# A change to a kernel

A Trainium2 kernel in raw Bass. Each change is traced through the code before it is run; then its result is given, and at the end why.

## The inputs

The reference program's inputs, by name, type and shape:

~~~text
L0_attn_x: float32 [8, 1024, 128]
L0_attn_time_maa_k: float32 [1, 1, 128]
L0_attn_time_maa_v: float32 [1, 1, 128]
L0_attn_time_maa_r: float32 [1, 1, 128]
L0_attn_time_maa_g: float32 [1, 1, 128]
L0_attn_time_decay: float32 [16, 1]
L0_attn_time_faaaa: float32 [16, 1]
L0_attn_Wr: float32 [128, 128]
L0_attn_Wk: float32 [128, 128]
L0_attn_Wv: float32 [128, 128]
L0_attn_Wg: float32 [128, 128]
L0_attn_Wo: float32 [128, 128]
L0_attn_ln_w: float32 [128]
L0_attn_ln_b: float32 [128]
L0_ffn_Wfc_s: float32 [128, 512]
L0_ffn_bfc_s: float32 [512]
L0_ffn_Wproj_s: float32 [512, 128]
L0_ffn_bproj_s: float32 [128]
L0_ffn_Wr: float32 [128, 8]
L0_ffn_Wfc: float32 [8, 128, 512]
L0_ffn_bfc: float32 [8, 512]
L0_ffn_Wproj: float32 [8, 512, 128]
L0_ffn_bproj: float32 [8, 128]
~~~

## The kernel

This version passes the check below. Parts that the changes do not touch are left out, as marked.

~~~python
import concourse.bass as bass
from concourse import mybir
from contextlib import ExitStack
F32 = mybir.dt.float32
F16 = mybir.dt.float16
U32 = mybir.dt.uint32
ALU = mybir.AluOpType
ACT = mybir.ActivationFunctionType
AX = mybir.AxisListType
B, T, C = 8, 1024, 128
H, N = 16, 8
P = 128
TOK = 512
Q = TOK // P
TILES = B * T // TOK
PAIRS = TILES // 2
E = 8
EXP = E + 1
HID = 512
J = HID // P
EPS_LN = 1e-5
EPS_GN = 1e-5 * 64
W_SCALE = 2.0 ** 8
X_SCALE = 2.0 ** 8
H_SCALE = 2.0 ** 6
FC_DESCALE = 1.0 / (W_SCALE * X_SCALE)
PROJ_DESCALE = 1.0 / (H_SCALE * W_SCALE)
NEWTON = 3
GUESS = 0x5F3759DF
R_, K_, V_, G_, O_ = range(5)
NB_BFC = EXP * J
NB = NB_BFC + 6
MAA_K, MAA_V, MAA_R, MAA_G, LN_W, LN_B = range(NB_BFC, NB)
RS = 4
CH = 512
def is_int(t):
    return isinstance(t, int)
def build(nc, x, maa_k, maa_v, maa_r, maa_g, decay, faaaa, wr, wk, wv, wg, wo, ln_w, ln_b,
          wfc_s, bfc_s, wproj_s, bproj_s, w_router, wfc, bfc, wproj, bproj, out):
    ctx = ExitStack()
    with ctx:
        def sb(name, shape, dt=F32):
            return ctx.enter_context(nc.sbuf_tensor(name, shape, dt))
        def sem(name):
            return ctx.enter_context(nc.semaphore(name))
# ... lines 46 to 49 left out
        wt = sb("wt", [P, 5, C])
        wvrep = sb("wvrep", [P, N, P])
# ... lines 52 to 59 left out
        wrt = sb("wrt", [P, E])
        wrt_hi = sb("wrt_hi", [P, E], F16)
        wrt_lo = sb("wrt_lo", [P, E], F16)
# ... lines 63 to 66 left out
        WORK = 16400
        work = sb("work", [P, WORK])
        cut_at = [0]
        def cut(n, dt=F32):
            words = n if dt == F32 else n // 2
            a = cut_at[0]
            cut_at[0] += words
            assert cut_at[0] <= WORK, cut_at
            v = work[:, a:a + words]
            return v if dt == F32 else v.bitcast(dt)
        xn = cut(TOK)
        xT = [cut(TOK + 1) for _ in range(2)]
        cut_at[0] += cut_at[0] % 2
        xx = cut(TOK)
        xmix_v = [cut(TOK) for _ in range(2)]
        xmix_k, xmix_r, xmix_g = (cut(TOK) for _ in range(3))
        kch = [cut(TOK) for _ in range(2)]
        rch = [cut(TOK) for _ in range(2)]
        kv = [cut(TOK) for _ in range(2)]
        S_AT = cut_at[0]
# ... lines 87 to 90 left out
        S = [cut(TOK + 2) for _ in range(N)]
# ... lines 92 to 102 left out
        A_END = cut_at[0]
# ... lines 104 to 120 left out
        xh = [cut(TOK, F16) for _ in range(2)]
        xl = [cut(TOK, F16) for _ in range(2)]
        h32 = [cut(TOK) for _ in range(J)]
        hh = [[cut(TOK, F16) for _ in range(J)] for _ in range(2)]
        hl = [[cut(TOK, F16) for _ in range(J)] for _ in range(2)]
# ... lines 126 to 154 left out
        bank = [ctx.enter_context(nc.psum_tensor(f"bank{i}", [P, 512], F32)) for i in range(8)]
# ... lines 156 to 161 left out
            "b_xst b_xmv b_xve b_xrs b_xn2 b_xn2T b_xh b_xl b_lg b_mx b_lgd b_ex b_se b_rse b_pr b_top b_tix "
            "b_s2 b_r2 b_g2 b_eq b_gate b_gT b_g9 b_bias b_acc "
            "b_fc b_gelu b_hi b_lo b_proj b_comb f_st f_mv f_ve f_rs f_dd f_ob").split()}
        bkA, bkB, bkC, bkD = bank[0:4]
        bkV, bkY = bank[4:6], bank[6:8]
        bkF, bkP, bkX, bkZ = bank[0:4], bank[4:6], bank[6], bank[7]
        def tile_of(res, t):
            return res[:, bass.ts(t, TOK)]
        def chunk_of(res, t, q):
            return res[:, bass.ds(t * TOK + q * P, P)]
        def w_hi(i):
            return wexp[:, i * CH:i * CH + CH // 2].bitcast(F16)
        def w_lo(i):
            return wexp[:, i * CH + CH // 2:(i + 1) * CH].bitcast(F16)
        def w_stage(i):
            return wexp[:, (i + 1) * CH:(i + 2) * CH]
        def wait_past(eng, name, value):
            if not isinstance(value, int) or value > 0:
                eng.wait_ge(s[name], value)
        def wait_apart(eng, name, value):
            if not isinstance(value, int):
                eng.to_reg(value)
            eng.wait_ge(s["const"], 1)
            eng.wait_ge(s[name], value)
        block = ctx.enter_context(nc.Block())
        @block.sync
        def _(sp):
# ... lines 189 to 198 left out
            sp.dma_start(wrt[:, :], w_router).then_inc(s["params_in"], 16)
            sp.dma_start(bprow[0:E, :], bproj).then_inc(s["params_in"], 16)
            sp.dma_start(bprow[E:EXP, :], bproj_s.rearrange("(a c) -> a c", a=1)).then_inc(s["params_in"], 16)
            xv = x.rearrange("b (k p) c -> p b k c", p=P)
            xd = xres[:, :].rearrange("p (b k c) -> p b k c", b=B, c=C)
            sp.dma_start(xd[:, 0, :, :], xv[:, 0, :, :]).then_inc(s["x_first_in"], 16)
            for b in range(1, B):
                sp.dma_start(xd[:, b, :, :], xv[:, b, :, :]).then_inc(s["x_second_in" if b == 1 else "x_rest_in"], 16)
            for e in range(EXP):
                sp.dma_start(w_stage(e), wfc[e] if e < E else wfc_s).then_inc(s["wexp_in"], 16)
            for e in range(EXP):
                src = wproj[e] if e < E else wproj_s
                sp.dma_start(w_stage(EXP + e).rearrange("p (j c) -> p j c", c=C),
                             src.rearrange("(j p) c -> p j c", p=P)).then_inc(s["wexp_in"], 16)
            with sp.Fori(0, PAIRS) as i:
                for half in range(2):
                    sp.wait_ge(s["f_ob"], 2 * i + half + 1)
                    sp.dma_start(out[bass.ds(i, 1), half * TOK:(half + 1) * TOK, :]
                                 .rearrange("b (k p) c -> p (b k) c", p=P),
                                 ob.rearrange("p (k c) -> p k c", c=C)).then_inc(s["out_done"], 16)
            sp.wait_ge(s["out_done"], 16 * TILES)
        N_PARAMS = 16 * (5 + 2 + 4 + 2 + 3 + 2)
        @block.gpsimd
        def _(pool):
# ... lines 223 to 249 left out
            def a_rstd(t, par):
                wait_past(pool, "a_xn", Q * t)
                rsqrt(variance(amv[par]), ave, ars, EPS_LN, "a_mv", Q * t + Q, "a_ve", "a_rstd", t)
                pool.tensor_scalar(anm, amv[par].rearrange("p (q two) -> p q two", two=2)[:, :, 0], -1.0, 0.0,
                                   ALU.mult, ALU.add).then_inc(s["a_nm"], 1)
                pool.wait_ge(s["a_rstd"], t + 1)
                pool.wait_ge(s["a_nm"], t + 1)
                pool.tensor_tensor(anmr, anm, ars, ALU.mult).then_inc(s["a_nmr"], 1)
            def a_shift(t, par, pair):
                pool.wait_ge(s["a_xT"], t + 1)
                if par:
                    pool.wait_ge(s["a_edge"], pair + 1)
                pool.tensor_tensor(xx, xT[par][:, 0:TOK], xT[par][:, 1:TOK + 1], ALU.subtract).then_inc(s["a_xx"], 1)
            def a_rs(t, par, m):
                n = N * t + m
                pool.wait_ge(s["a_sel"], n + 1)
                if m == 0:
                    pool.wait_ge(s["a_r"], t + 1)
                pool.wait_ge(s["a_scan"], n + 1)
                pool.tensor_tensor(rS[m % RS], S[m][:, 0:TOK], rch[par], ALU.mult).then_inc(s["a_rs"], 1)
            def a_ruk(t, par):
                wait_past(pool, "a_rk_ps", t)
                pool.wait_ge(s["a_r"], t + 1)
                pool.wait_ge(s["a_uk"], t + 1)
                pool.tensor_tensor(ruk, uk, rch[par], ALU.mult).then_inc(s["a_ruk"], 1)
            def a_tile(pair, par):
                t = 2 * pair + par
                last, ending = (is_int(t) and v for v in (t == TILES - 1, t >= TILES - 2))
                for m in range(N):
                    if m == 7 and not last:
                        a_ruk(t + 1, 1 - par)
                    a_rs(t, par, m)
                    if m == 0 and not last:
                        a_shift(t + 1, 1 - par, pair)
                    if m == 3 and not ending:
                        a_rstd(t + 2, par)
            pool.wait_ge(s["const"], 7)
            a_rstd(0, 0)
            pool.wait_ge(s["xt0_zero"], 1)
            a_rstd(1, 1)
            a_shift(0, 0, 0)
            a_ruk(0, 0)
            a_tile(0, 0)
            a_tile(0, 1)
            with pool.Fori(1, PAIRS - 1) as i:
                a_tile(i, 0)
                a_tile(i, 1)
            a_tile(PAIRS - 1, 0)
            a_tile(PAIRS - 1, 1)
            def g_piece(u, e, up):
                if e == 2:
                    wait_apart(pool, "g_v", u + 1)
                    pool.tensor_scalar(gve, v64, 1.0 / N, EPS_GN, ALU.mult, ALU.add).then_inc(s["g_ve"], 1)
                    wait_apart(pool, "g_ve", u + 1)
                    pool.tensor_scalar(ghv, gve, -0.5, 0.0, ALU.mult, ALU.add).then_inc(s["g_hv"], 1)
                if 3 <= e < 3 + NEWTON:
                    n = 4 * NEWTON * u + 4 * (e - 3)
                    if e == 3:
                        pool.wait_ge(s["g_guess"], u + 1)
                        pool.wait_ge(s["g_hv"], u + 1)
                    else:
                        pool.wait_ge(s["g_newton"], n)
                    pool.tensor_tensor(gsq, grs, grs, ALU.mult).then_inc(s["g_newton"], 1)
                    pool.wait_ge(s["g_newton"], n + 1)
                    pool.tensor_tensor(gtm, gsq, ghv, ALU.mult).then_inc(s["g_newton"], 1)
                    wait_apart(pool, "g_newton", n + 2)
                    pool.tensor_scalar(gtf, gtm, 1.0, 1.5, ALU.mult, ALU.add).then_inc(s["g_newton"], 1)
                    pool.wait_ge(s["g_newton"], n + 3)
                    pool.tensor_tensor(grs, grs, gtf, ALU.mult).then_inc(s["g_newton"], 1)
                if e == 3 + NEWTON:
                    wait_past(pool, "b_ynT", u - 1)
                    pool.wait_ge(s["g_newton"], 4 * NEWTON * (u + 1))
                    pool.tensor_tensor(yn[up].rearrange("p (h m) -> p h m", m=N),
                                       yc.rearrange("p (h m) -> p h m", m=N),
                                       grs.unsqueeze(2).to_broadcast([P, Q * H, N]), ALU.mult).then_inc(s["g_yn"], 1)
# ... lines 325 to 346 left out
            def b_piece(u, e):
                if e == 2:
                    b_gate(u)
                if e == 3:
                    b_ors(u)
                if e == 4:
                    b_x1(u)
                if e == 5:
                    b_xrs(u)
# ... lines 356 to 360 left out
            def b_tile(t, tp):
                for e in range(EXP):
                    for j in range(J):
                        b_hi(t, EXP * t + e, j, (EXP * tp + e) % 2)
                    if not is_int(t) or t > 0:
                        f_piece(t - 1, e)
                    if not is_int(t) or t + 1 < TILES:
                        b_piece(t + 1, e)
                    if not is_int(t) or t + 2 < TILES:
                        g_piece(t + 2, e, tp)
            for u in range(2):
                for e in range(EXP):
                    g_piece(u, e, u)
            for e in range(EXP):
                b_piece(0, e)
            b_tile(0, 0)
            b_tile(1, 1)
            with pool.Fori(1, PAIRS - 1) as i:
                b_tile(2 * i, 0)
# ... lines 380 to 385 left out
        def _(act):
            def copy(o, i):
                return act.activation(o, i, ACT.Copy)
# ... lines 389 to 400 left out
            def a_xT(t, par):
                act.wait_ge(s["a_xT_ps"], t + 1)
                copy(xT[par][:, 1:TOK + 1], bkA[:, :]).then_inc(s["a_xT"], 1)
                if par:
                    wait_past(act, "a_xT", t)
                    copy(xT[1][:, 0:1], xT[0][:, TOK:TOK + 1]).then_inc(s["a_edge"], 1)
            def a_xn(t):
                wait_past(act, "a_xT_ps", t)
                act.wait_ge(s["a_nmr"], t + 1)
                for q in range(Q):
                    act.activation(xn[:, q * P:(q + 1) * P], chunk_of(xres, t, q), ACT.Identity,
                                   bias=anmr[:, q:q + 1], scale=ars[:, q:q + 1]).then_inc(s["a_xn"], 1)
            def a_k(t, par):
                act.wait_ge(s["a_k_ps"], t + 1)
                copy(kch[par], bkC[:, :]).then_inc(s["a_k"], 1)
                wait_past(act, "a_ruk", t)
                act.activation(uk, bkC[:, :], ACT.Copy, scale=ucol[:, 0:1]).then_inc(s["a_uk"], 1)
            def a_r(t, par):
                act.wait_ge(s["a_r_ps"], t + 1)
                copy(rch[par], bkB[:, :]).then_inc(s["a_r"], 1)
            def a_g(t):
                act.wait_ge(s["a_g_ps"], t + 1)
                act.activation(tile_of(gres, t), bkD[:, :], ACT.Gelu).then_inc(s["a_g"], 1)
            def a_rk(t):
                act.wait_ge(s["a_rk_ps"], t + 1)
                wait_past(act, "a_yu", t)
                copy(rk, bkB[:, 0:Q * H]).then_inc(s["a_rk"], 1)
            def a_yev(t, b):
                act.wait_ge(s["a_sel"], N * t + N // 2 * (b + 1) + RS)
                copy(ych[b], bkY[b][:, :]).then_inc(s["a_yev"], 1)
            def a_tile(t, par, first, last, ending):
                if not last:
                    a_xT(t + 1, 1 - par)
                a_rk(t)
                if not first:
                    a_yev(t - 1, 1)
                a_yev(t, 0)
                if not last:
                    a_k(t + 1, 1 - par)
                    a_r(t + 1, 1 - par)
                if not ending:
                    a_xn(t + 2)
                if not last:
                    a_g(t + 1)
            a_xn(0)
            act.wait_ge(s["setup_ev"], 8)
            a_xT(0, 0)
            a_k(0, 0)
            a_r(0, 0)
            a_g(0)
            a_xn(1)
            a_tile(0, 0, True, False, False)
            a_tile(1, 1, False, False, False)
            with act.Fori(1, PAIRS - 1) as i:
                a_tile(2 * i, 0, False, False, False)
                a_tile(2 * i + 1, 1, False, False, False)
            a_tile(TILES - 2, 0, False, False, True)
            a_tile(TILES - 1, 1, False, True, True)
            a_yev(TILES - 1, 1)
            act.wait_ge(s["wexp_in"], 16 * 2 * EXP)
            for i in range(2 * EXP):
                if i:
                    act.wait_ge(s["split_lo"], i)
                act.activation(w_hi(i), w_stage(i), ACT.Copy, scale=W_SCALE).then_inc(s["split_hi"], 1)
            def g_piece(u, e):
                if e == 1:
                    act.wait_ge(s["g_yc"], u + 1)
                    act.activation(sq, yc, ACT.Square).then_inc(s["g_sq"], 1)
            def b_piece(u, e, up):
                if e == 1:
                    act.wait_ge(s["b_ynT"], u + 1)
                    act.activation(zT, bkX[:, :], ACT.Identity, bias=pcol[:, LN_B:LN_B + 1],
                                   scale=pcol[:, LN_W:LN_W + 1]).then_inc(s["b_zT"], 1)
                if e == 6:
                    act.wait_ge(s["b_xn2T"], u + 1)
                    act.activation(xh[up], bkX[:, :], ACT.Copy, scale=X_SCALE).then_inc(s["b_xh"], 1)
                if e == 8:
                    act.wait_ge(s["b_lgd"], u + 1)
                    act.activation(ex, lg, ACT.Exp, scale=FC_DESCALE).then_inc(s["b_ex"], 1)
# ... lines 480 to 482 left out
            def b_bias(u, up):
                wait_past(act, "f_dd", Q * (u - 1))
                act.wait_ge(s["b_bias"], u + 1)
                copy(acc[up], bkZ[:, :]).then_inc(s["b_acc"], 1)
# ... lines 487 to 492 left out
            def b_tile(t, tp):
                for e in range(EXP):
                    if e == 0:
                        b_g9(t)
                    for j in range(J):
                        b_gelu(EXP * t + e, e, j)
                    if e == 0:
                        b_bias(t, tp)
                    if not is_int(t) or t + 1 < TILES:
                        b_piece(t + 1, e, 1 - tp)
                    if not is_int(t) or t + 2 < TILES:
                        g_piece(t + 2, e)
            for u in range(2):
                for e in range(EXP):
                    g_piece(u, e)
            for e in range(EXP):
                b_piece(0, e, 0)
            b_tile(0, 0)
            b_tile(1, 1)
            with act.Fori(1, PAIRS - 1) as i:
# ... lines 513 to 517 left out
        def _(dve):
# ... lines 519 to 525 left out
            def a_stats(t, par):
                wait_past(dve, "a_mv", Q * t)
                for q in range(Q):
                    dve.bn_stats(ast[:, 6 * q:6 * q + 6], chunk_of(xres, t, q)).then_inc(s["a_stats"], 1)
            def a_moments(t, par):
                wait_past(dve, "a_nmr", t - 1)
                wait_apart(dve, "a_stats", Q * t + Q)
                for q in range(Q):
                    dve.bn_aggr(amv[par][:, 2 * q:2 * q + 2], ast[:, 6 * q:6 * q + 6]).then_inc(s["a_mv"], 1)
            def a_mix(t, par, n, col):
                if n == 0:
                    dve.wait_ge(s["a_xx"], t + 1)
                if n:
                    wait_past(dve, ("a_k_ps", "a_r_ps", "a_g_ps")[n - 1], t)
                dve.scalar_tensor_tensor(out=(xmix_v[par], xmix_k, xmix_r, xmix_g)[n], in0=xx, scalar=pcol[:, col:col + 1],
                                         in1=xT[par][:, 1:TOK + 1], op0=ALU.mult, op1=ALU.add).then_inc(s["a_mix"], 1)
            MIX = (MAA_V, MAA_K, MAA_R, MAA_G)
            MIX_AT = (2, 3, 5, 6)
# ... lines 544 to 555 left out
            def a_scan(t, m):
                n = N * t + m
                dve.wait_ge(s["a_kv"], n + 1)
                dve.wait_ge(s["a_carry"], n + 1)
                dve.tensor_tensor_scan(S[m][:, 1:TOK + 1], wcol[:, 0:1].to_broadcast([P, TOK]), kv[m % 2],
                                       S[m][:, 0:1], ALU.mult, ALU.add).then_inc(s["a_scan"], 1)
            def a_yu(t):
                dve.wait_ge(s["a_vt"], t + 1)
                dve.wait_ge(s["a_rk"], t + 1)
                dve.tensor_tensor(tile_of(yres, t).rearrange("p (h m) -> p h m", m=N),
                                  bkA[:, :].rearrange("p (h m) -> p h m", m=N),
                                  rk.unsqueeze(2).to_broadcast([P, Q * H, N]), ALU.mult).then_inc(s["a_yu"], 1)
            def a_y(t):
                dve.wait_ge(s["a_yu"], t + 1)
                for b in range(2):
                    dve.wait_ge(s["a_yT"], 2 * t + b + 1)
                    y = tile_of(yres, t).rearrange("p (q h b g) -> p q h b g", h=H, b=2, g=4)[:, :, :, b, :]
                    ps = (bkC, bkD)[b][:, :].rearrange("p (q g h) -> p q h g", g=4, h=32)[:, :, 0:H, :]
                    dve.tensor_tensor(y, ps, y, ALU.add).then_inc(s["a_y"], 1)
            def a_tile(t, par):
                first, last, ending = (is_int(t) and v for v in (t == 0, t == TILES - 1, t >= TILES - 2))
                for m in range(N):
                    a_kv(t, par, m)
                    if m == 0 and not ending:
                        if is_int(t) and t == 0:
                            dve.wait_ge(s["x_second_in"], 16)
                        a_stats(t + 2, par)
                    if m == 1 and not ending:
                        a_moments(t + 2, par)
                    if m in MIX_AT and not last:
                        n = MIX_AT.index(m)
                        a_mix(t + 1, 1 - par, n, MIX[n])
                    if m == 4 and not first:
                        a_y(t - 1)
                    if m == 7:
                        a_yu(t)
                    a_scan(t, m)
            dve.wait_ge(s["x_first_in"], 16)
            a_stats(0, 0)
            a_moments(0, 0)
            a_stats(1, 1)
            a_moments(1, 1)
            dve.wait_ge(s["setup_ev"], 8)
            for m in range(N):
                src = wt[:, V_, :].rearrange("p (h m) -> p h m", m=N)[:, :, m:m + 1].to_broadcast([P, H, N])
                dve.tensor_copy(wvrep[:, m, :].rearrange("p (h n) -> p h n", n=N), src).then_inc(s["wvrep_done"], 1)
            dve.scalar_tensor_tensor(out=wrt_lo[:, :], in0=wrt[:, :], scalar=W_SCALE, in1=wrt_hi[:, :],
                                     op0=ALU.mult, op1=ALU.subtract).then_inc(s["wvrep_done"], 1)
            for n in range(4):
                a_mix(0, 0, n, MIX[n])
            dve.wait_ge(s["decay_r"], 2)
            a_tile(0, 0)
            a_tile(1, 1)
            dve.wait_ge(s["x_rest_in"], 16 * (B - 2))
            with dve.Fori(1, PAIRS - 1) as i:
                a_tile(2 * i, 0)
                a_tile(2 * i + 1, 1)
            a_tile(TILES - 2, 0)
            a_tile(TILES - 1, 1)
            a_y(TILES - 1)
            for i in range(2 * EXP):
                dve.wait_ge(s["split_hi"], i + 1)
                dve.scalar_tensor_tensor(out=w_lo(i), in0=w_stage(i), scalar=W_SCALE, in1=w_hi(i),
                                         op0=ALU.mult, op1=ALU.subtract).then_inc(s["split_lo"], 1)
            def stats(src, st, mv, s_st, s_mv, t):
                for q in range(Q):
                    dve.bn_stats(st[:, 6 * q:6 * q + 6], src(q)).then_inc(s[s_st], 1)
                wait_apart(dve, s_st, Q * t + Q)
                for q in range(Q):
                    dve.bn_aggr(mv[:, 2 * q:2 * q + 2], st[:, 6 * q:6 * q + 6]).then_inc(s[s_mv], 1)
            def normalise(dst, src, mv, rs, s_out):
                for q in range(Q):
                    sub_scale(dst[:, q * P:(q + 1) * P], src(q), mv[:, 2 * q:2 * q + 1],
                              rs[:, q:q + 1]).then_inc(s[s_out], 1)
# ... lines 630 to 633 left out
            def g_piece(u, e):
                y3 = tile_of(yres, u).rearrange("p (h m) -> p h m", m=N)
                if e == 0:
                    dve.tensor_reduce(s64, y3, AX.X, ALU.add).then_inc(s["g_s"], 1)
                    wait_past(dve, "g_yn", u)
                    dve.wait_ge(s["g_s"], u + 1)
                    dve.scalar_tensor_tensor(out=yc.rearrange("p (h m) -> p h m", m=N),
                                             in0=s64.unsqueeze(2).to_broadcast([P, Q * H, N]), scalar=-1.0 / N,
                                             in1=y3, op0=ALU.mult, op1=ALU.add).then_inc(s["g_yc"], 1)
                if e == 1:
                    dve.wait_ge(s["g_sq"], u + 1)
                    dve.tensor_reduce(v64, sq.rearrange("p (h m) -> p h m", m=N), AX.X, ALU.add).then_inc(s["g_v"], 1)
                if e == 2:
                    dve.wait_ge(s["g_ve"], u + 1)
                    dve.tensor_scalar(gshift, gve.bitcast(U32), 1, None, ALU.logical_shift_right)\
                       .then_inc(s["g_shift"], 1)
                    dve.wait_ge(s["g_shift"], u + 1)
                    dve.tensor_scalar(grs.bitcast(U32), gshift, -1.0, float(GUESS), ALU.mult, ALU.add)\
                       .then_inc(s["g_guess"], 1)
# ... lines 653 to 717 left out
            def b_lo(g, j, par):
                n = J * g + j
                dve.wait_ge(s["b_hi"], n + 1)
                dve.scalar_tensor_tensor(out=hl[par][j], in0=h32[j], scalar=H_SCALE, in1=hh[par][j],
                                         op0=ALU.mult, op1=ALU.subtract).then_inc(s["b_lo"], 1)
            def b_comb(t, g, e, tp, par):
                dve.wait_ge(s["b_proj"], g + 1 + 2)
                if e == 0:
                    dve.wait_ge(s["b_acc"], t + 1)
                for q in range(Q):
                    a = acc[tp][:, q * P:(q + 1) * P]
                    dve.wait_ge(s["b_comb"], Q * g + q + 1 - Q + 2 * Q)
                    dve.scalar_tensor_tensor(out=a, in0=bkP[par][:, q * P:(q + 1) * P],
                                             scalar=gates[tp][:, q, e:e + 1], in1=a,
                                             op0=ALU.mult, op1=ALU.add).then_inc(s["b_comb"], 1)
# ... lines 733 to 739 left out
            def b_tile(t, tp):
                for e in range(EXP):
                    g = EXP * t + e
                    par = (EXP * tp + e) % 2
                    for j in range(J):
                        b_lo(g, j, par)
                    if e:
                        b_comb(t, g - 1, e - 1, tp, 1 - par)
                    if not is_int(t) or t > 0:
                        if e == 0:
                            b_comb(t - 1, g - 1, EXP - 1, 1 - tp, 1 - par)
                            f_stats(t - 1, 1 - tp)
                        if e == 1:
                            f_norm(t - 1, 1 - tp)
                    if not is_int(t) or t + 1 < TILES:
                        b_piece(t + 1, e, 1 - tp)
                    if not is_int(t) or t + 2 < TILES:
                        g_piece(t + 2, e)
            for u in range(2):
                for e in range(EXP):
                    g_piece(u, e)
            for e in range(EXP):
                b_piece(0, e, 0)
            b_tile(0, 0)
            b_tile(1, 1)
            with dve.Fori(1, PAIRS - 1) as i:
# ... lines 766 to 773 left out
        def _(pe):
            def mm(o, lhsT, rhs, start=True, stop=True, **k):
                return pe.matmul(o, lhsT, rhs, start=start, stop=stop, **k)
# ... lines 777 to 784 left out
            def a_T(t):
                pe.wait_ge(s["a_xn"], Q * t + Q)
                wait_past(pe, "a_yu", t - 1)
                for q in range(Q):
                    i = pe.transpose(bkA[:, q * P:(q + 1) * P], xn[:, q * P:(q + 1) * P], ident[:, :])
                i.then_inc(s["a_xT_ps"], 1)
            def a_k(t):
                pe.wait_ge(s["a_mix"], 4 * t + 2)
                wait_past(pe, "a_y", 2 * t - 2)
                mm(bkC[:, :], wt[:, K_, :], xmix_k).then_inc(s["a_k_ps"], 1)
            def a_r(t):
                pe.wait_ge(s["a_mix"], 4 * t + 3)
                wait_past(pe, "a_rk", t)
                mm(bkB[:, :], wt[:, R_, :], xmix_r).then_inc(s["a_r_ps"], 1)
            def a_g(t):
                pe.wait_ge(s["a_mix"], 4 * t + 4)
                mm(bkD[:, :], wt[:, G_, :], xmix_g).then_inc(s["a_g_ps"], 1)
            def a_vrep(t, par, m, lead):
                if not lead:
                    pe.wait_ge(s["a_kv"], N * t + m - 1)
                mm(bkV[m % 2][:, :], wvrep[:, m, :], xmix_v[par]).then_inc(s["a_vrep"], 1)
            def a_sel(t, m):
                if m % 4 == 0:
                    wait_past(pe, "a_yev", 2 * t - 1 + m // 4)
                pe.wait_ge(s["a_rs"], N * t + m + 1)
                g = 32 * (m % 4)
                mm(bkY[m // 4][g:g + 32, :], sel[:, :], rS[m % RS]).then_inc(s["a_sel"], 1)
# ... lines 812 to 821 left out
            def a_yT(t):
                for b in range(2):
                    pe.wait_ge(s["a_yev"], 2 * t + b + 1)
                    if not is_int(t) or t + 1 < TILES:
                        pe.wait_ge(s["a_g" if b else "a_uk"], t + 2)
                    for q in range(Q):
                        i = pe.transpose((bkC, bkD)[b][:, q * P:(q + 1) * P], ych[b][:, q * P:(q + 1) * P],
                                         ident[:, :])
                    i.then_inc(s["a_yT"], 1)
            def a_tile(t, par, first, last):
                for m in range(N):
                    if m + 2 < N:
                        a_vrep(t, par, m + 2, False)
                    elif not last:
                        a_vrep(t + 1, 1 - par, m + 2 - N, False)
                    if m == 0 and not last:
                        a_T(t + 1)
                    if m >= 2:
                        a_sel(t, m - 2)
                    elif not first:
                        a_sel(t - 1, m + N - 2)
                    if m == 1:
                        a_rk(t)
                    if m == 2 and not first:
                        a_yT(t - 1)
                    if m == 3:
                        a_vtok(t, par, last)
                    if m == 5 and not last:
                        a_k(t + 1)
                    if m == 6 and not last:
                        a_r(t + 1)
                    if m == 7 and not last:
                        a_g(t + 1)
            pe.wait_ge(s["setup_ev"], 8)
            pe.wait_ge(s["decay_r"], 2)
            a_T(0)
            a_k(0)
            a_r(0)
            a_g(0)
            pe.wait_ge(s["wvrep_done"], N + 1)
            a_vrep(0, 0, 0, True)
            a_vrep(0, 0, 1, True)
            a_tile(0, 0, True, False)
            a_tile(1, 1, False, False)
            with pe.Fori(1, PAIRS - 1) as i:
                a_tile(2 * i, 0, False, False)
                a_tile(2 * i + 1, 1, False, False)
            a_tile(TILES - 2, 0, False, False)
            a_tile(TILES - 1, 1, False, True)
            a_sel(TILES - 1, N - 2)
            a_sel(TILES - 1, N - 1)
            a_yT(TILES - 1)
            def b_piece(u, e, up):
                if e == 1:
                    wait_past(pe, "b_g9", u)
                    pe.wait_ge(s["g_yn"], u + 1)
                    for q in range(Q):
                        i = pe.transpose(bkX[:, q * P:(q + 1) * P], yn[up][:, q * P:(q + 1) * P], ident[:, :])
                    i.then_inc(s["b_ynT"], 1)
                if e == 2:
                    wait_past(pe, "b_acc", u)
                    pe.wait_ge(s["b_zz"], u + 1)
                    for q in range(Q):
                        i = mm(bkZ[:, q * P:(q + 1) * P], zz[:, q * P:(q + 1) * P], wt[:, O_, :])
                    i.then_inc(s["b_o"], 1)
                if e == 6:
                    pe.wait_ge(s["b_xn2"], Q * u + Q)
                    for q in range(Q):
                        i = pe.transpose(bkX[:, q * P:(q + 1) * P], xn2[:, q * P:(q + 1) * P], ident[:, :])
                    i.then_inc(s["b_xn2T"], 1)
                if e == 7:
                    pe.wait_ge(s["b_xl"], u + 1)
                    for q in range(Q):
                        xs = slice(q * P, (q + 1) * P)
                        o = bkZ[:, q * E:(q + 1) * E]
                        mm(o, xh[up][:, xs], wrt_lo[:, :], True, False)
                        mm(o, xl[up][:, xs], wrt_hi[:, :], False, False)
                        i = mm(o, xh[up][:, xs], wrt_hi[:, :], False, True)
                    i.then_inc(s["b_lg"], 1)
# ... lines 901 to 905 left out
            def b_bias(u):
                pe.wait_ge(s["b_g9"], u + 1)
                for q in range(Q):
                    i = mm(bkZ[:, q * P:(q + 1) * P], g9[:, q * P:(q + 1) * P], bps[:, :])
                i.then_inc(s["b_bias"], 1)
            def b_fc(g, e, up, lead):
                for j in range(J):
                    if not lead:
                        pe.wait_ge(s["b_gelu"], J * (g - 1) + j + 1)
                    js = slice(j * P, (j + 1) * P)
                    mm(bkF[j][:, :], w_lo(e)[:, js], xh[up], True, False)
                    mm(bkF[j][:, :], w_hi(e)[:, js], xl[up], False, False)
                    mm(bkF[j][:, :], w_hi(e)[:, js], xh[up], False, True).then_inc(s["b_fc"], 1)
            def b_proj(g, e, par):
                pe.wait_ge(s["b_lo"], J * (g + 1) + J)
                pe.wait_ge(s["b_comb"], Q * (g + 1))
                for q in range(Q):
                    o = bkP[par][:, q * P:(q + 1) * P]
                    qs = slice(q * P, (q + 1) * P)
                    for j in range(J):
                        js = slice(j * P, (j + 1) * P)
                        mm(o, hl[par][j][:, qs], w_hi(EXP + e)[:, js], j == 0, False)
                        mm(o, hh[par][j][:, qs], w_lo(EXP + e)[:, js], False, False)
                        i = mm(o, hh[par][j][:, qs], w_hi(EXP + e)[:, js], False, j == J - 1)
                i.then_inc(s["b_proj"], 1)
            def b_tile(t, tp):
                last = is_int(t) and t + 1 == TILES
                for e in range(EXP):
                    g = EXP * t + e
                    if not last:
                        b_piece(t + 1, e, 1 - tp)
                    if e == 0:
                        b_gT(t, tp)
                    if e + 1 < EXP:
                        b_fc(g + 1, e + 1, tp, False)
                    elif not last:
                        b_fc(g + 1, 0, 1 - tp, False)
                    if e == 0:
                        b_bias(t)
                    b_proj(g, e, (EXP * tp + e) % 2)
            pe.wait_ge(s["a_y"], 2 * TILES)
            for e in range(EXP):
                b_piece(0, e, 0)
            pe.wait_ge(s["split_lo"], 2 * EXP)
            b_fc(0, 0, 0, True)
            b_tile(0, 0)
            b_tile(1, 1)
# ... lines 953 to 957 left out
_INS = ['L0_attn_x', 'L0_attn_time_maa_k', 'L0_attn_time_maa_v', 'L0_attn_time_maa_r', 'L0_attn_time_maa_g',
# ... lines 959 to 961 left out
_OUT = (8, 1024, 128)
def kernel(**inputs):
# ... lines 964 to 968 left out
    for name in _INS:
        a = _np.ascontiguousarray(inputs[name])
        arrays[f"in_{name}"] = a
        args.append(nc.dram_tensor(f"in_{name}", a.shape, mybir.dt.from_np(a.dtype), kind="ExternalInput").ap())
    args.append(nc.dram_tensor("out_0", _OUT, F32, kind="ExternalOutput").ap())
# ... lines 974 to 977 left out
~~~

## The check

Each version is built for the chip and then run in the instruction-level simulator with its race detector on. The run must end, and the outputs must be finite and agree with the reference within bounds. A version can fail by a data race, a semaphore race, a deadlock, NaN or inf, wrong values, a read of memory that it has not written, or a refusal by the build. The simulator fills memory that was never written with NaN and refuses most reads of bytes that still belong to an earlier tile.

## Change 1, to the kernel above

~~~diff
--- before.py
+++ after.py
@@ -32,6 +32,7 @@
 NB = NB_BFC + 6
 MAA_K, MAA_V, MAA_R, MAA_G, LN_W, LN_B = range(NB_BFC, NB)
 RS = 4
+SPLIT_AHEAD = 9
 CH = 512
 def is_int(t):
     return isinstance(t, int)
@@ -78,8 +79,8 @@
         xT = [cut(TOK + 1) for _ in range(2)]
         cut_at[0] += cut_at[0] % 2
         xx = cut(TOK)
+        xmix_k, xmix_r, xmix_g = (cut(TOK) for _ in range(3))
         xmix_v = [cut(TOK) for _ in range(2)]
-        xmix_k, xmix_r, xmix_g = (cut(TOK) for _ in range(3))
         kch = [cut(TOK) for _ in range(2)]
         rch = [cut(TOK) for _ in range(2)]
         kv = [cut(TOK) for _ in range(2)]
@@ -162,19 +163,26 @@
             "b_xst b_xmv b_xve b_xrs b_xn2 b_xn2T b_xh b_xl b_lg b_mx b_lgd b_ex b_se b_rse b_pr b_top b_tix "
             "b_s2 b_r2 b_g2 b_eq b_gate b_gT b_g9 b_bias b_acc "
             "b_fc b_gelu b_hi b_lo b_proj b_comb f_st f_mv f_ve f_rs f_dd f_ob").split()}
-        bkA, bkB, bkC, bkD = bank[0:4]
-        bkV, bkY = bank[4:6], bank[6:8]
+        bkA, bkB, bkC, bkD = bank[7], bank[6], bank[2], bank[3]
+        bkV, bkY = bank[4:6], bank[0:2]
         bkF, bkP, bkX, bkZ = bank[0:4], bank[4:6], bank[6], bank[7]
         def tile_of(res, t):
             return res[:, bass.ts(t, TOK)]
         def chunk_of(res, t, q):
             return res[:, bass.ds(t * TOK + q * P, P)]
+        def fc(e):
+            return 2 * e
+        def proj(e):
+            return 2 * e + 1
         def w_hi(i):
             return wexp[:, i * CH:i * CH + CH // 2].bitcast(F16)
         def w_lo(i):
             return wexp[:, i * CH + CH // 2:(i + 1) * CH].bitcast(F16)
         def w_stage(i):
             return wexp[:, (i + 1) * CH:(i + 2) * CH]
+        def chunks_at(e):
+            done = SPLIT_AHEAD + (2 * e if e < 2 else e + 2)
+            return range(done, min(done + (2 if e < 2 else 1), 2 * EXP))
         def wait_past(eng, name, value):
             if not isinstance(value, int) or value > 0:
                 eng.wait_ge(s[name], value)
@@ -205,10 +213,9 @@
             for b in range(1, B):
                 sp.dma_start(xd[:, b, :, :], xv[:, b, :, :]).then_inc(s["x_second_in" if b == 1 else "x_rest_in"], 16)
             for e in range(EXP):
-                sp.dma_start(w_stage(e), wfc[e] if e < E else wfc_s).then_inc(s["wexp_in"], 16)
-            for e in range(EXP):
+                sp.dma_start(w_stage(fc(e)), wfc[e] if e < E else wfc_s).then_inc(s["wexp_in"], 16)
                 src = wproj[e] if e < E else wproj_s
-                sp.dma_start(w_stage(EXP + e).rearrange("p (j c) -> p j c", c=C),
+                sp.dma_start(w_stage(proj(e)).rearrange("p (j c) -> p j c", c=C),
                              src.rearrange("(j p) c -> p j c", p=P)).then_inc(s["wexp_in"], 16)
             with sp.Fori(0, PAIRS) as i:
                 for half in range(2):
@@ -278,24 +285,13 @@
                 for m in range(N):
                     if m == 7 and not last:
                         a_ruk(t + 1, 1 - par)
-                    a_rs(t, par, m)
                     if m == 0 and not last:
                         a_shift(t + 1, 1 - par, pair)
+                    a_rs(t, par, m)
+                    if last and m >= 2:
+                        g_piece(0, m, 0)
                     if m == 3 and not ending:
                         a_rstd(t + 2, par)
-            pool.wait_ge(s["const"], 7)
-            a_rstd(0, 0)
-            pool.wait_ge(s["xt0_zero"], 1)
-            a_rstd(1, 1)
-            a_shift(0, 0, 0)
-            a_ruk(0, 0)
-            a_tile(0, 0)
-            a_tile(0, 1)
-            with pool.Fori(1, PAIRS - 1) as i:
-                a_tile(i, 0)
-                a_tile(i, 1)
-            a_tile(PAIRS - 1, 0)
-            a_tile(PAIRS - 1, 1)
             def g_piece(u, e, up):
                 if e == 2:
                     wait_apart(pool, "g_v", u + 1)
@@ -368,11 +364,23 @@
                         b_piece(t + 1, e)
                     if not is_int(t) or t + 2 < TILES:
                         g_piece(t + 2, e, tp)
-            for u in range(2):
-                for e in range(EXP):
-                    g_piece(u, e, u)
+            pool.wait_ge(s["const"], 7)
+            a_rstd(0, 0)
+            pool.wait_ge(s["xt0_zero"], 1)
+            a_rstd(1, 1)
+            a_shift(0, 0, 0)
+            a_ruk(0, 0)
+            a_tile(0, 0)
+            a_tile(0, 1)
+            with pool.Fori(1, PAIRS - 1) as i:
+                a_tile(i, 0)
+                a_tile(i, 1)
+            a_tile(PAIRS - 1, 0)
+            a_tile(PAIRS - 1, 1)
             for e in range(EXP):
                 b_piece(0, e)
+            for e in range(EXP):
+                g_piece(1, e, 1)
             b_tile(0, 0)
             b_tile(1, 1)
             with pool.Fori(1, PAIRS - 1) as i:
@@ -410,6 +418,12 @@
                 for q in range(Q):
                     act.activation(xn[:, q * P:(q + 1) * P], chunk_of(xres, t, q), ACT.Identity,
                                    bias=anmr[:, q:q + 1], scale=ars[:, q:q + 1]).then_inc(s["a_xn"], 1)
+            def split(i):
+                if i == 0:
+                    act.wait_ge(s["wexp_in"], 16 * 2 * EXP)
+                else:
+                    act.wait_ge(s["split_lo"], i)
+                act.activation(w_hi(i), w_stage(i), ACT.Copy, scale=W_SCALE).then_inc(s["split_hi"], 1)
             def a_k(t, par):
                 act.wait_ge(s["a_k_ps"], t + 1)
                 copy(kch[par], bkC[:, :]).then_inc(s["a_k"], 1)
@@ -431,37 +445,26 @@
             def a_tile(t, par, first, last, ending):
                 if not last:
                     a_xT(t + 1, 1 - par)
+                else:
+                    g_piece(0, 1)
                 a_rk(t)
                 if not first:
                     a_yev(t - 1, 1)
+                if t == TILES - 2 if is_int(t) else False:
+                    split(0)
+                if last:
+                    split(1)
+                    split(2)
                 a_yev(t, 0)
+                if last:
+                    split(3)
                 if not last:
                     a_k(t + 1, 1 - par)
-                    a_r(t + 1, 1 - par)
                 if not ending:
                     a_xn(t + 2)
                 if not last:
+                    a_r(t + 1, 1 - par)
                     a_g(t + 1)
-            a_xn(0)
-            act.wait_ge(s["setup_ev"], 8)
-            a_xT(0, 0)
-            a_k(0, 0)
-            a_r(0, 0)
-            a_g(0)
-            a_xn(1)
-            a_tile(0, 0, True, False, False)
-            a_tile(1, 1, False, False, False)
-            with act.Fori(1, PAIRS - 1) as i:
-                a_tile(2 * i, 0, False, False, False)
-                a_tile(2 * i + 1, 1, False, False, False)
-            a_tile(TILES - 2, 0, False, False, True)
-            a_tile(TILES - 1, 1, False, True, True)
-            a_yev(TILES - 1, 1)
-            act.wait_ge(s["wexp_in"], 16 * 2 * EXP)
-            for i in range(2 * EXP):
-                if i:
-                    act.wait_ge(s["split_lo"], i)
-                act.activation(w_hi(i), w_stage(i), ACT.Copy, scale=W_SCALE).then_inc(s["split_hi"], 1)
             def g_piece(u, e):
                 if e == 1:
                     act.wait_ge(s["g_yc"], u + 1)
@@ -498,15 +501,37 @@
                         b_gelu(EXP * t + e, e, j)
                     if e == 0:
                         b_bias(t, tp)
+                    if is_int(t) and t == 0:
+                        for i in chunks_at(e):
+                            split(i)
                     if not is_int(t) or t + 1 < TILES:
                         b_piece(t + 1, e, 1 - tp)
                     if not is_int(t) or t + 2 < TILES:
                         g_piece(t + 2, e)
-            for u in range(2):
-                for e in range(EXP):
-                    g_piece(u, e)
-            for e in range(EXP):
-                b_piece(0, e, 0)
+            a_xn(0)
+            act.wait_ge(s["setup_ev"], 8)
+            a_xT(0, 0)
+            a_k(0, 0)
+            a_r(0, 0)
+            a_g(0)
+            a_xn(1)
+            a_tile(0, 0, True, False, False)
+            a_tile(1, 1, False, False, False)
+            with act.Fori(1, PAIRS - 1) as i:
+                a_tile(2 * i, 0, False, False, False)
+                a_tile(2 * i + 1, 1, False, False, False)
+            a_tile(TILES - 2, 0, False, False, True)
+            a_tile(TILES - 1, 1, False, True, True)
+            b_piece(0, 1, 0)
+            split(4)
+            a_yev(TILES - 1, 1)
+            split(5)
+            split(6)
+            g_piece(1, 1)
+            b_piece(0, 6, 0)
+            split(7)
+            b_piece(0, 8, 0)
+            split(8)
             b_tile(0, 0)
             b_tile(1, 1)
             with act.Fori(1, PAIRS - 1) as i:
@@ -559,6 +584,10 @@
                 dve.wait_ge(s["a_carry"], n + 1)
                 dve.tensor_tensor_scan(S[m][:, 1:TOK + 1], wcol[:, 0:1].to_broadcast([P, TOK]), kv[m % 2],
                                        S[m][:, 0:1], ALU.mult, ALU.add).then_inc(s["a_scan"], 1)
+            def split(i):
+                dve.wait_ge(s["split_hi"], i + 1)
+                dve.scalar_tensor_tensor(out=w_lo(i), in0=w_stage(i), scalar=W_SCALE, in1=w_hi(i),
+                                         op0=ALU.mult, op1=ALU.subtract).then_inc(s["split_lo"], 1)
             def a_yu(t):
                 dve.wait_ge(s["a_vt"], t + 1)
                 dve.wait_ge(s["a_rk"], t + 1)
@@ -587,36 +616,16 @@
                         a_mix(t + 1, 1 - par, n, MIX[n])
                     if m == 4 and not first:
                         a_y(t - 1)
+                    if m == 4 and ending and not last:
+                        split(0)
+                    if last:
+                        if m % 2 == 0:
+                            g_piece(0, m // 2)
+                        if m in (3, 5, 6):
+                            split(m - 2 if m == 3 else m - 3)
                     if m == 7:
                         a_yu(t)
                     a_scan(t, m)
-            dve.wait_ge(s["x_first_in"], 16)
-            a_stats(0, 0)
-            a_moments(0, 0)
-            a_stats(1, 1)
-            a_moments(1, 1)
-            dve.wait_ge(s["setup_ev"], 8)
-            for m in range(N):
-                src = wt[:, V_, :].rearrange("p (h m) -> p h m", m=N)[:, :, m:m + 1].to_broadcast([P, H, N])
-                dve.tensor_copy(wvrep[:, m, :].rearrange("p (h n) -> p h n", n=N), src).then_inc(s["wvrep_done"], 1)
-            dve.scalar_tensor_tensor(out=wrt_lo[:, :], in0=wrt[:, :], scalar=W_SCALE, in1=wrt_hi[:, :],
-                                     op0=ALU.mult, op1=ALU.subtract).then_inc(s["wvrep_done"], 1)
-            for n in range(4):
-                a_mix(0, 0, n, MIX[n])
-            dve.wait_ge(s["decay_r"], 2)
-            a_tile(0, 0)
-            a_tile(1, 1)
-            dve.wait_ge(s["x_rest_in"], 16 * (B - 2))
-            with dve.Fori(1, PAIRS - 1) as i:
-                a_tile(2 * i, 0)
-                a_tile(2 * i + 1, 1)
-            a_tile(TILES - 2, 0)
-            a_tile(TILES - 1, 1)
-            a_y(TILES - 1)
-            for i in range(2 * EXP):
-                dve.wait_ge(s["split_hi"], i + 1)
-                dve.scalar_tensor_tensor(out=w_lo(i), in0=w_stage(i), scalar=W_SCALE, in1=w_hi(i),
-                                         op0=ALU.mult, op1=ALU.subtract).then_inc(s["split_lo"], 1)
             def stats(src, st, mv, s_st, s_mv, t):
                 for q in range(Q):
                     dve.bn_stats(st[:, 6 * q:6 * q + 6], src(q)).then_inc(s[s_st], 1)
@@ -745,6 +754,9 @@
                         b_lo(g, j, par)
                     if e:
                         b_comb(t, g - 1, e - 1, tp, 1 - par)
+                    if is_int(t) and t == 0:
+                        for i in chunks_at(e):
+                            split(i)
                     if not is_int(t) or t > 0:
                         if e == 0:
                             b_comb(t - 1, g - 1, EXP - 1, 1 - tp, 1 - par)
@@ -755,11 +767,44 @@
                         b_piece(t + 1, e, 1 - tp)
                     if not is_int(t) or t + 2 < TILES:
                         g_piece(t + 2, e)
-            for u in range(2):
-                for e in range(EXP):
-                    g_piece(u, e)
-            for e in range(EXP):
-                b_piece(0, e, 0)
+            dve.wait_ge(s["x_first_in"], 16)
+            a_stats(0, 0)
+            a_moments(0, 0)
+            a_stats(1, 1)
+            a_moments(1, 1)
+            dve.wait_ge(s["setup_ev"], 8)
+            for m in range(N):
+                src = wt[:, V_, :].rearrange("p (h m) -> p h m", m=N)[:, :, m:m + 1].to_broadcast([P, H, N])
+                dve.tensor_copy(wvrep[:, m, :].rearrange("p (h n) -> p h n", n=N), src).then_inc(s["wvrep_done"], 1)
+            dve.scalar_tensor_tensor(out=wrt_lo[:, :], in0=wrt[:, :], scalar=W_SCALE, in1=wrt_hi[:, :],
+                                     op0=ALU.mult, op1=ALU.subtract).then_inc(s["wvrep_done"], 1)
+            for n in range(4):
+                a_mix(0, 0, n, MIX[n])
+            dve.wait_ge(s["decay_r"], 2)
+            a_tile(0, 0)
+            a_tile(1, 1)
+            dve.wait_ge(s["x_rest_in"], 16 * (B - 2))
+            with dve.Fori(1, PAIRS - 1) as i:
+                a_tile(2 * i, 0)
+                a_tile(2 * i + 1, 1)
+            a_tile(TILES - 2, 0)
+            a_tile(TILES - 1, 1)
+            b_piece(0, 2, 0)
+            split(4)
+            b_piece(0, 3, 0)
+            a_y(TILES - 1)
+            b_piece(0, 4, 0)
+            split(5)
+            b_piece(0, 5, 0)
+            split(6)
+            g_piece(1, 0)
+            b_piece(0, 6, 0)
+            b_piece(0, 7, 0)
+            split(7)
+            g_piece(1, 1)
+            g_piece(1, 2)
+            b_piece(0, 8, 0)
+            split(8)
             b_tile(0, 0)
             b_tile(1, 1)
             with dve.Fori(1, PAIRS - 1) as i:
@@ -830,12 +875,12 @@
                     i.then_inc(s["a_yT"], 1)
             def a_tile(t, par, first, last):
                 for m in range(N):
+                    if m == 0 and not last:
+                        a_T(t + 1)
                     if m + 2 < N:
                         a_vrep(t, par, m + 2, False)
                     elif not last:
                         a_vrep(t + 1, 1 - par, m + 2 - N, False)
-                    if m == 0 and not last:
-                        a_T(t + 1)
                     if m >= 2:
                         a_sel(t, m - 2)
                     elif not first:
@@ -852,25 +897,6 @@
                         a_r(t + 1)
                     if m == 7 and not last:
                         a_g(t + 1)
-            pe.wait_ge(s["setup_ev"], 8)
-            pe.wait_ge(s["decay_r"], 2)
-            a_T(0)
-            a_k(0)
-            a_r(0)
-            a_g(0)
-            pe.wait_ge(s["wvrep_done"], N + 1)
-            a_vrep(0, 0, 0, True)
-            a_vrep(0, 0, 1, True)
-            a_tile(0, 0, True, False)
-            a_tile(1, 1, False, False)
-            with pe.Fori(1, PAIRS - 1) as i:
-                a_tile(2 * i, 0, False, False)
-                a_tile(2 * i + 1, 1, False, False)
-            a_tile(TILES - 2, 0, False, False)
-            a_tile(TILES - 1, 1, False, True)
-            a_sel(TILES - 1, N - 2)
-            a_sel(TILES - 1, N - 1)
-            a_yT(TILES - 1)
             def b_piece(u, e, up):
                 if e == 1:
                     wait_past(pe, "b_g9", u)
@@ -909,14 +935,18 @@
                     i = mm(bkZ[:, q * P:(q + 1) * P], g9[:, q * P:(q + 1) * P], bps[:, :])
                 i.then_inc(s["b_bias"], 1)
             def b_fc(g, e, up, lead):
+                if is_int(g) and g < EXP:
+                    pe.wait_ge(s["split_lo"], fc(e) + 1)
                 for j in range(J):
                     if not lead:
                         pe.wait_ge(s["b_gelu"], J * (g - 1) + j + 1)
                     js = slice(j * P, (j + 1) * P)
-                    mm(bkF[j][:, :], w_lo(e)[:, js], xh[up], True, False)
-                    mm(bkF[j][:, :], w_hi(e)[:, js], xl[up], False, False)
-                    mm(bkF[j][:, :], w_hi(e)[:, js], xh[up], False, True).then_inc(s["b_fc"], 1)
+                    mm(bkF[j][:, :], w_lo(fc(e))[:, js], xh[up], True, False)
+                    mm(bkF[j][:, :], w_hi(fc(e))[:, js], xl[up], False, False)
+                    mm(bkF[j][:, :], w_hi(fc(e))[:, js], xh[up], False, True).then_inc(s["b_fc"], 1)
             def b_proj(g, e, par):
+                if is_int(g) and g < EXP:
+                    pe.wait_ge(s["split_lo"], proj(e) + 1)
                 pe.wait_ge(s["b_lo"], J * (g + 1) + J)
                 pe.wait_ge(s["b_comb"], Q * (g + 1))
                 for q in range(Q):
@@ -924,9 +954,9 @@
                     qs = slice(q * P, (q + 1) * P)
                     for j in range(J):
                         js = slice(j * P, (j + 1) * P)
-                        mm(o, hl[par][j][:, qs], w_hi(EXP + e)[:, js], j == 0, False)
-                        mm(o, hh[par][j][:, qs], w_lo(EXP + e)[:, js], False, False)
-                        i = mm(o, hh[par][j][:, qs], w_hi(EXP + e)[:, js], False, j == J - 1)
+                        mm(o, hl[par][j][:, qs], w_hi(proj(e))[:, js], j == 0, False)
+                        mm(o, hh[par][j][:, qs], w_lo(proj(e))[:, js], False, False)
+                        i = mm(o, hh[par][j][:, qs], w_hi(proj(e))[:, js], False, j == J - 1)
                 i.then_inc(s["b_proj"], 1)
             def b_tile(t, tp):
                 last = is_int(t) and t + 1 == TILES
@@ -943,10 +973,32 @@
                     if e == 0:
                         b_bias(t)
                     b_proj(g, e, (EXP * tp + e) % 2)
+            pe.wait_ge(s["setup_ev"], 8)
+            pe.wait_ge(s["decay_r"], 2)
+            a_T(0)
+            a_k(0)
+            a_r(0)
+            a_g(0)
+            pe.wait_ge(s["wvrep_done"], N + 1)
+            a_vrep(0, 0, 0, True)
+            a_vrep(0, 0, 1, True)
+            a_tile(0, 0, True, False)
+            a_tile(1, 1, False, False)
+            with pe.Fori(1, PAIRS - 1) as i:
+                a_tile(2 * i, 0, False, False)
+                a_tile(2 * i + 1, 1, False, False)
+            a_tile(TILES - 2, 0, False, False)
+            a_tile(TILES - 1, 1, False, True)
+            pe.wait_ge(s["a_rk"], TILES)
+            b_piece(0, 1, 0)
+            a_sel(TILES - 1, N - 2)
+            a_sel(TILES - 1, N - 1)
+            pe.wait_ge(s["a_yu"], TILES)
+            b_piece(0, 2, 0)
+            a_yT(TILES - 1)
+            b_piece(0, 6, 0)
             pe.wait_ge(s["a_y"], 2 * TILES)
-            for e in range(EXP):
-                b_piece(0, e, 0)
-            pe.wait_ge(s["split_lo"], 2 * EXP)
+            b_piece(0, 7, 0)
             b_fc(0, 0, 0, True)
             b_tile(0, 0)
             b_tile(1, 1)
~~~

### Trace

1. Hunks in order.
   - Adds `SPLIT_AHEAD = 9`.
   - `work`: `xmix_k/r/g` are cut before `xmix_v`.
   - PSUM: `bkA, bkB` become banks 7, 6 and `bkY` becomes banks 0, 1.
   - `fc`, `proj` and `chunks_at` interleave the `wexp` chunks.
   - SP: DMAs follow the new chunk order.
   - Pool: `a_shift` goes before `a_rs`; `g_piece(0, m, 0)` enters the last tile; then `b_piece(0, *)`, then `g_piece(1, *)`.
   - ACT: `split` is spread out; `a_r` follows `a_xn`; `g_piece(0, 1)` enters the last tile.
   - DVE: `g_piece(0, 0..3)` and splits enter the last tile; the tail is interleaved.
   - PE: `a_T` goes before `a_vrep`; `split_lo` waits are added; the tail is interleaved.

2. Chunk mapping. `fc(e)` and `proj(e)` give 0..17 once each; SP writes `w_stage` of those and PE reads `w_hi/w_lo` of those. Split i overwrites chunk i, the stage of i-1. ACT waits `split_lo >= i` before writing, so DVE has finished reading stage i-1. `split(0)` waits `wexp_in` 288 = 16·18, covering every DMA. This mapping agrees everywhere.

3. Split count. Prefix splits on ACT: 0 (tile 14), 1, 2, 3 (tile 15), 4..8 (tail), nine in all. DVE: 0 at tile 14 m=4; 1, 2, 3 at m=3, 5, 6; 4..8 in the tail. `chunks_at`: e=0 gives 9, 10; e=1 gives 11, 12; e=2..6 give 13..17; e=7 is `range(18, 18)`; e=8 is `range(19, 18)`, empty. The total is 18 on both engines, in the same order.

4. Does PE wait for a chunk that comes too late? In `b_tile(0, 0)`, `b_fc(e+1)` waits `split_lo >= 2e+3` and `b_proj(e)` waits 2e+2. Nine exist at entry, enough through e=3. At e=4, 11 is met by splits 9, 10 of e=0. At e=7, 17 is met by split 16 of e=5; `b_proj(8)` needs 18, met at e=6. Later tiles do not wait, but PE has passed 18 at `proj(8)`. Closed.

5. `a_shift` moved ahead of `a_rs`. Before, `a_scan` of the same tile stood between the last reader of `xx` and its overwrite. Can `a_shift(t+1)` now overwrite `xx` while DVE runs `a_mix(t)` n=3? Pool waits `a_xT >= t+2`; ACT increments it after `a_xT_ps >= t+2`; PE issues `a_T(t+1)` after passing `a_g(t)`'s `pe.wait_ge(s["a_mix"], 4 * t + 4)`. For t=0 that is 4, for t=14 it is 60. The order is carried by waits. Closed.

6. `a_T` before `a_vrep`. `a_T(t+1)` waits `a_xn` and `a_yu >= t`, the latter from DVE tile t-1 m=7. That DVE point does not need `a_vrep(t, 2)`; `a_kv(t, 0)` and `(t, 1)` are fed from m=6, 7 of the previous tile. `a_xn(t+2)` before `a_r(t+1)` needs `a_T(t+1)` and Pool's `a_rstd` at m=3, both ahead of `a_ruk(t+1)` at m=7. No cycle.

7. Last tile, t=15.
   - DVE m=0 `g_piece(0, 0)` produces `g_yc`; ACT squares it first in its tile; DVE m=2 reduces and gives `g_v`.
   - Pool m=2 gives `g_ve` after `a_rs(2)`, which needs `a_scan(2)`, just after that reduction. DVE m=4 gives `g_guess` before `a_scan(4)`. Pool's m=3 piece waits for that guess after issuing `a_rs(3)`, and DVE needs nothing later from Pool to reach it.
   - The Newton counts 1..12 run at m=3, 4, 5; `g_yn` follows at m=6.

8. Splits in that tile. DVE m=3 waits ACT `split(1)`, which follows `a_rk` and `a_yev(14, 1)`; those need PE m=1 and `a_sel(14, 7)`. PE m=1 needs `a_kv` only through m=1. DVE m=6 waits `split(3)`, behind `a_yev(15, 0)`: `a_sel` 8·15+4+4 = 128, so `a_sel(15, 3)` at PE m=5, fed by `a_rs(3)`. PE m=5 needs `a_kv(5)`, issued before DVE m=6. Closed.

9. Bank reuse. `b_piece(0, 1)` writes `bkX`, bank 6, formerly `bkB`: `pe.wait_ge(s["a_rk"], TILES)` covers its last reader. `b_piece(0, 2)` writes bank 7, formerly `bkA`: `a_yu >= 16` covers it. `b_fc` writes banks 0..3 (`bkY`, `bkC`, `bkD`) after `a_y >= 32`, which also covers `a_yev` through `a_yT`. The Trainium skill's PSUM page says two engines on one bank and quadrant must be guarded; these waits are that guard.

10. Tail order. ACT `b_piece(0, 1)` needs `g_yn`, from Pool m=6, and PE then runs `a_sel(15, 6)` and `(15, 7)` with no ACT dependence. `split(4)` needs DVE `split(3)`; `a_yev(15, 1)` follows, so `a_yT(15)` and DVE `a_y(15)` can proceed. ACT `g_piece(1, 1)` waits `g_yc` 2 from DVE `g_piece(1, 0)`, placed before DVE `b_piece(0, 6)`. `yc` is protected by `wait_past(dve, "g_yn", u)` with u=1, and the same wait lets `sq`, `v64` and `grs` be reused.

11. DVE `g_piece(1, 2)` waits `g_ve` 2, which Pool gives only after all of `b_piece(0, *)`. Would a Pool piece at e≥6 wait for DVE `b_piece(0, 8)`? The printed Pool pieces end at e=5; the DVE pieces and ACT and PE leftovers are omitted. The visible part has no cycle.

12. Overlay in `work`. In the last tile `xn`, `xT`, `xx` and `xmix_k/r/g` occupy words 0..3585 (512 + 1026 + 512 + 1536) and have no further uses: PE's `a_g(15)` is their last, at m=7 of tile 14. `xmix_v[1]`, still read by `a_vrep`, now starts at 4098 instead of 2562. Seven 512-word tiles fit below 3586. Where `yc`, `sq`, `yn` and `zT` lie is omitted; the move only enlarges the dead prefix. No conflict can be shown.

13. No fault follows from the printed lines. The riskiest new access is PE's early write of bank 6 and bank 7 during the end of phase A, closed by `a_rk >= TILES` and `a_yu >= TILES`. The residual doubt is the omitted layout and pieces. The forecast is that the version passes.

Verdict before the run: it passes the check (chance of passing: 69 in 100).

### Result

The version passed the check.

## Why change 1 passed

A near version deadlocked:

~~~text
DeadlockException: Deadlock detected!
simulate(): machine quiescent with 55 timeline(s) still parked — deadlock:
  core 0 I-10454: parked on SemWait { wait: SyncWait { sync_type: semaphore, id: 208, ant_name: Some("f_ob"), wait_mode: sem_ge_reg, wait_value: None, wait_reg: Some("SP_tmp_103") }, receive_overhead_ns: 0 }
  core 0 I-2097: parked on SemWait { wait: SyncWait { sync_type: semaphore, id: 117, ant_name: Some("split_lo"), wait_mode: sem_ge_imm, wait_value: Some(2), wait_reg: None }, receive_overhead_ns: 8 }
[cut]
~~~

From that version to this one:

~~~diff
--- before.py
+++ after.py
@@ -446,4 +446,6 @@
                 if not last:
                     a_xT(t + 1, 1 - par)
+                else:
+                    g_piece(0, 1)
                 a_rk(t)
                 if not first:
@@ -452,5 +454,4 @@
                     split(0)
                 if last:
-                    g_piece(0, 1)
                     split(1)
                     split(2)
@@ -619,6 +620,6 @@
                         split(0)
                     if last:
-                        if m < 3:
-                            g_piece(0, m)
+                        if m % 2 == 0:
+                            g_piece(0, m // 2)
                         if m in (3, 5, 6):
                             split(m - 2 if m == 3 else m - 3)
~~~

The fragile place is the last tile (15), where `g_piece(0, e)` threads DVE, ACT and Pool into the scan loop. Pool issues `a_rs(t, par, m)` first, which waits `a_scan` `n + 1`, and only then `g_piece(0, m, 0)`. So `g_ve` appears only after `a_scan(15, 2)`, count 123.

On DVE, `g_piece(0, 2)` waits `g_ve`, and each scan is issued after that step's piece. With `if m % 2 == 0: g_piece(0, m // 2)` the wait falls at m = 4, after scans 2 and 3 are issued. `g_v` is issued at m = 2, before scan 2, so Pool can produce `g_ve`.

The near version had `if m < 3: g_piece(0, m)`. At m = 2 DVE waited for `g_ve` while `a_scan(15, 2)` stood behind that wait; Pool waited for that scan. DVE therefore never reached `split(1)` at m = 3.

The message agrees: a wait on `split_lo` for 2 is parked, likely ACT's `split(2)`, and SP's `f_ob` wait is downstream. The Pool and DVE waits of the cycle are not in the shown part, so the pair is read from the code. The deciding rule is from the code: each engine meets its waits in program order.

On a chip. No chip run of this version is shown, and a pass in the simulator leaves that open.

The trace in hindsight. The forecast was right, and step 7 decided it: `g_ve` follows `a_scan(2)`, and DVE first waits for it at m=4.

Step 10 is false in "with no ACT dependence". `a_sel(15, 6)` needs `a_rs(15, 6)`, hence `a_scan(15, 6)`, which DVE issues after its own `split(3)`; that waits for ACT's `split(3)`. It is harmless, since ACT issues `split(3)` before `b_piece(0, 1)`.

Step 8's mapping of 128 to `a_sel(15,3)` silently assumes `a_sel` starts at 4, in left-out lines; the final wait of 132 against 128 printed increments supports it. Steps 11 and 12 rested on left-out pieces and layout; the pass settles both for the simulator only.

To carry over. When work that passes between engines is threaded into a loop, check for each new wait whether the producing engine must first pass a wait on something the waiting engine issues later in the same iteration.
